# A change to a kernel

A Trainium2 kernel in raw Bass. Each change is traced through the code before it is run; then its result is given, and at the end why.

## The inputs

From the reference program:

~~~python
kernel_name = 'mk_adaln_d2_jaxref_r8_9ed50a'
~~~

The reference program's inputs, by name, type and shape:

~~~text
L0_attn_x: float32 [4, 512, 128]
L0_attn_proj_w: float32 [128, 384]
L0_attn_proj_b: float32 [384]
L0_attn_filter_time: float32 [2, 1, 256, 128]
L0_ffn_W_up: float32 [512, 128]
L0_ffn_W_down: float32 [128, 512]
L0_ffn_W_q: float32 [512, 128]
L0_ffn_keys: float32 [4, 64, 2, 64]
L0_ffn_down_embed: float32 [512, 128]
L0_ffn_up_embed: float32 [512, 128]
L0_c: float32 [4, 128]
L0_wmod: float32 [128, 768]
L1_attn_Wq: float32 [128, 2048]
L1_attn_Wk: float32 [128, 2048]
L1_attn_Wv: float32 [128, 2048]
L1_attn_Wo: float32 [1024, 128]
L1_attn_lq1: float32 [64]
L1_attn_lk1: float32 [64]
L1_attn_lq2: float32 [64]
L1_attn_lk2: float32 [64]
L1_ffn_ln_gamma: float32 [128]
L1_ffn_ln_beta: float32 [128]
L1_ffn_abel_w: float32 [128, 128]
L1_ffn_abel_b: float32 [128]
L1_ffn_moe_gate_w: float32 [128, 8]
L1_ffn_moe_gate_b: float32 [8]
L1_ffn_ew1: float32 [8, 128, 256]
L1_ffn_eb1: float32 [8, 256]
L1_ffn_ew2: float32 [8, 256, 128]
L1_ffn_eb2: float32 [8, 128]
L1_ffn_gens: float32 [3, 128, 128]
L1_ffn_gc_w: float32 [256, 1]
L1_ffn_gc_b: float32 [1]
L1_c: float32 [4, 128]
L1_wmod: float32 [128, 768]
~~~

## The kernel

This version passes the check below. Parts that the changes do not touch are left out, as marked.

~~~python
from contextlib import ExitStack
from itertools import chain
import numpy as np
import concourse.bass as bass
from concourse import mybir
from concourse.alu_op_type import AluOpType as ALU
F32 = mybir.dt.float32
BF16 = mybir.dt.bfloat16
F32R = mybir.dt.float32r
U32 = mybir.dt.uint32
ACT = mybir.ActivationFunctionType
AX = mybir.AxisListType
MAX_REDUCE = bass.bass_isa.ReduceOp.max
P = 128
B, S, D = 4, 512, 128
NT = S // P
# ... lines 17 to 20 left out
EXPERTS = 512
XROWS = EXPERTS // KEYS
H1, DH = 16, 64
PAIRS = H1 // 2
LAMBDA_INIT = 0.8
E1, HID1, K1 = 8, 256, 2
HC = HID1 // P
NROT = 3
EPS = 1e-5
MAX_SQUARINGS = 16
EXPM_THETA = 0.5
# ... lines 32 to 38 stand in the diff
    k = np.concatenate([np.arange(0, TAPS, 2), np.arange(1, TAPS, 2)])
    t = np.arange(n)
    ang = 2 * np.pi * ((k[:, None] * t[None, :]) % n) / n
    cos, sin = np.cos(ang), np.sin(ang)
# ... lines 43 to 62 left out
    small[0, 16:80] = 32.0 * np.arange(KEYS)
    small[0, 80:96] = EXPM_THETA * 2.0 ** np.arange(MAX_SQUARINGS)
    small[0, 96:113] = 2.0 ** -np.arange(MAX_SQUARINGS + 1)
    small[0, 113:130] = np.arange(MAX_SQUARINGS + 1)
# ... lines 67 to 78 stand in the diff
class Own:
    def __init__(self, engine, sem):
        self.engine, self.sem, self.n = engine, sem, 0
    def did(self, instruction):
        instruction.then_inc(self.sem, 1)
        self.n += 1
        return self.n
    def settle(self, n=None):
        self.engine.wait_ge(self.sem, self.n if n is None else n)
def beside(main, side, pace):
    due = 0.0
    for share in main:
        due += pace if share is None else share
        while side is not None and due >= 1:
            due -= 1
            if next(side, StopIteration) is StopIteration:
                side = None
    for _ in side or ():
        pass
def build(nc, a, out):
    es = ExitStack()
    with es:
        def sb(name, shape, dt=F32):
            return es.enter_context(nc.sbuf_tensor(name, shape, dt))
        def sem(name):
            return es.enter_context(nc.semaphore(name))
        bank = [es.enter_context(nc.psum_tensor(f"bank{i}", [P, 512], F32)) for i in range(8)]
        V, A, T, G, SP = nc.vector, nc.scalar, nc.tensor, nc.gpsimd, nc.sync
# ... lines 107 to 109 left out
        def carve(i, phase, shape):
            words = int(np.prod(shape[1:]))
            at = carved.get((i, phase), 0)
            carved[i, phase] = at + words
            assert at + words <= ARENA[i], (i, phase)
            names = "abcd"[:len(shape) - 1]
            v = arena[i][:, at:at + words]
            if len(shape) == 2:
                return v
            return v.rearrange(f"p ({' '.join(names)}) -> p {' '.join(names)}", **dict(zip(names, shape[1:])))
        small = sb("small", [P, 256])
        ident = sb("ident", [P, P])
        cT = [sb(f"cT{l}", [P, B]) for l in range(2)]
        wmod = [carve(0, "setup", [P, 6 * D]) for _ in range(2)]
        taps = carve(0, "setup", [P, ORDER, TAPS // P, D])
        c_filt = carve(0, "setup", [P, 3, TAPS // P, TAPS])
# ... lines 126 to 132 stand in the diff
        proj_b = sb("proj_b", [P, (ORDER + 1) * D])
        c_fwd = sb("c_fwd_sb", [P, TAPS // P, S])
        c_inv = sb("c_inv_sb", [P, S // P, TAPS])
        w_up = sb("w_up", [P, I_UP])
        w_down = sb("w_down", [P, I_UP // P, D])
        downT = sb("downT", [P, EXPERTS])
# ... lines 139 to 145 stand in the diff
        abel_w = sb("abel_w", [P, D])
        abel_b = sb("abel_b", [P, D])
        gate_w = sb("gate_w", [P, E1])
        gate_b = sb("gate_b", [P, E1])
        ew1 = sb("ew1", [P, E1, HID1])
        eb1T = sb("eb1T", [P, E1 * HC])
# ... lines 152 to 158 stand in the diff
        modT = [sb(f"modT{l}", [P, 6, B]) for l in range(2)]
        MOD_ROWS = (2, 4)
        modB = [sb(f"modB{l}", [P, B, n, D]) for l, n in enumerate(MOD_ROWS)]
        signs = silB
        gate_neg = carve(0, "setup", [P, 2, B, D])
        filt = sb("filt", [P, ORDER, 3, 2, D])
        msim = sb("msim", [P, 2, PH, KEYS])
        mpair = sb("mpair", [P, PH, XROWS, KEYS])
# ... lines 167 to 176 stand in the diff
        over = sb("xm_over", [P, MAX_SQUARINGS, NROT])
# ... lines 178 to 180 left out
        scale = sb("xm_scale", [P, NROT])
        rotT, rot = xb3[:, 0, 0, :], xb3[:, 0, 1, :]
        x1 = sb("x1", [P, NT, D])
        hT0 = sb("hT0", [P, S])
        hT1 = sb("hT1", [P, S])
# ... lines 186 to 189 left out
        xhat = [sb(f"xhat{l}", [P, NT, D]) for l in range(2)]
# ... lines 191 to 195 left out
        ex = lambda shape: carve(0, "experts", shape)
# ... lines 197 to 224 left out
        chf = chosen[:, :, :, :].rearrange("p h a b -> p h (a b)")
# ... lines 226 to 242 stand in the diff
        ltop = sb("ltop", [P, NT, TOP])
# ... lines 244 to 250 left out
        BANK_S, BANK_T, BO, BM, B6, B7 = bank[0:2], bank[2:4], bank[4], bank[5], bank[6], bank[7]
        def tiles(ap):
            return ap.rearrange("p (t d) -> p t d", t=NT)
        def rows(ap):
# ... lines 255 to 266 stand in the diff
            "ln_var", "ln_rstd", "ln_xhat", "ln_ps", "h_ready"))
        cv_proj, cv_pv, cv_fold, cv_spec, cv_kept, cv_prod, cv_inv, cv_even = (sem(n) for n in (
            "cv_proj", "cv_pv", "cv_fold", "cv_spec", "cv_kept", "cv_prod", "cv_inv", "cv_even"))
        ff_up, ff_silu, ff_sim, ff_gd, ff_simk, ff_gdk, ff_yval, ff_nb, ff_yd, ff_ep, ff_zp = (sem(n) for n in (
            "ff_up", "ff_silu", "ff_sim", "ff_gd", "ff_simk", "ff_gdk", "ff_yval", "ff_nb", "ff_yd", "ff_ep", "ff_zp"))
# ... lines 272 to 280 stand in the diff
            "mx_lg", "mx_abin", "mx_up", "mx_h1", "mx_idx", "mx_abel", "mx_lw", "mx_w", "mx_wps", "mx_wT", "mx_bias", "mx_e", "mx_free"))
        mx_dot, mx_res, mx_scaled, mx_base, mx_gin, mx_gate, mx_out = (sem(n) for n in (
            "mx_dot", "mx_res", "mx_scaled", "mx_base", "mx_gin", "mx_gate", "mx_out"))
        dve, act, pool = Own(V, dve_own), Own(A, act_own), Own(G, pool_own)
        def sync_program():
            SP.dma_start(small[:, :], a["c_small"][0:1, :].broadcast_to([P, 256])).then_inc(setup_in, 16)
            SP.dma_start(ident[:, :], a["c_ident"]).then_inc(setup_in, 16)
# ... lines 288 to 295 left out
            SP.dma_start(lam_in, a["lam"].rearrange("(o q) c -> o q c", o=1).broadcast_to([P, 4, DH])).then_inc(setup_in, 16)
            SP.dma_start(maskf, a["c_mask"]).then_inc(setup_in, 16)
# ... lines 298 to 305 left out
            SP.dma_start(downT[:, :], a["downT"]).then_inc(layer0_in, 16)
# ... lines 307 to 313 stand in the diff
            SP.dma_start(abel_w[:, :], a["abel_w"]).then_inc(layer1_in, 16)
            SP.dma_start(abel_b[:, :], a["abel_b"][0:1, :].broadcast_to([P, D])).then_inc(layer1_in, 16)
            SP.dma_start(gate_w[:, :], a["gate_w"]).then_inc(layer1_in, 16)
            SP.dma_start(gate_b[:, :], a["gate_b"][0:1, :].broadcast_to([P, E1])).then_inc(layer1_in, 16)
            SP.dma_start(ew1[:, :, :], a["ew1"].rearrange("e d h -> d e h")).then_inc(layer1_in, 16)
# ... lines 319 to 325 stand in the diff
                    SP.wait_ge(ho_x1, b + 1)
                    SP.dma_start(x0[:, :, :], a["x"][b + 1].rearrange("(t p) d -> p t d", p=P)).then_inc(x_in, 16)
                placed = out[b].rearrange("(t p) d -> p t d", p=P)
                for t in range(NT):
                    SP.wait_ge(mx_out, NT * b + t + 1)
                    SP.dma_start(placed[:, t, :], res[:, t, :]).then_inc(stored, 16)
            SP.wait_ge(stored, 16 * NT * B)
        def setup_tensor():
            T.wait_ge(setup_in, SETUP_IN)
# ... lines 335 to 340 left out
            for l in range(2):
                if l == 1:
                    T.wait_ge(mod_kept, B)
                for b in range(B):
                    T.matmul(bank[1 + b][:, :], silB[:, l, b, :], wmod[l][:, 2 * D:6 * D], start=True, stop=True).then_inc(mod_wide, 1)
# ... lines 346 to 362 left out
        def setup_scalar():
            A.wait_ge(setup_in, SETUP_IN)
# ... lines 365 to 367 left out
            A.activation(lam_s[:, :], lam_s[:, :], ACT.Exp).then_inc(lam_exp, 1)
# ... lines 369 to 375 stand in the diff
                          silT[:, :, :].rearrange("p l b -> p (l b)").unsqueeze(2).broadcast_to([P, 2 * B, P])).then_inc(sil_rows, 1)
            for b in range(B):
                V.wait_ge(mod_wide, b + 1)
                V.tensor_copy(modB[0][:, b, :, :], bank[1 + b][:, :].rearrange("p (s d) -> p s d", s=4)[:, 0::3, :]).then_inc(mod_kept, 1)
            for b in range(B):
                V.wait_ge(mod_wide, B + b + 1)
                V.tensor_copy(modB[1][:, b, :, :], bank[1 + b][:, :].rearrange("p (s d) -> p s d", s=4)).then_inc(mod_kept, 1)
# ... lines 383 to 402 left out
            V.tensor_reduce(lam_s[:, :], lam_p[:, :, :], AX.X, ALU.add).then_inc(lam_sum, 1)
# ... lines 404 to 421 left out
            for h in range(PH):
                dve.did(V.tensor_tensor(mpair[:, h, :, :],
                                        msim[:, 0, h, 0:XROWS].unsqueeze(2).broadcast_to([P, XROWS, KEYS]),
# ... lines 425 to 449 stand in the diff
        def product(i):
            return bank[i][:, 0:2 * D].rearrange("p (s d) -> p s d", s=2)
        def flat(t):
            return t[:, :, :, :].rearrange("p i s d -> p (i s) d")
        def rotations_tensor():
            def products(left, right, n):
                T.wait_ge(xm_ready, n)
                for i in range(NROT):
                    for side in range(2):
                        last = T.matmul(bank[i][:, side * D:(side + 1) * D], left[:, i, 1 - side, :], right[:, i, side, :],
# ... lines 460 to 465 stand in the diff
            products(xb2, xb, 2)
            yield
            yield
            yield from idle(3)
            products(xb3, xp, 3)
            yield from idle(3)
            yield
            products(xb3, xe, 4)
            yield from idle(3)
            yield
            for k in range(MAX_SQUARINGS):
                products(xe, xe, 5 + k)
                yield from idle(3)
            T.wait_ge(xm_ready, 5 + MAX_SQUARINGS)
            T.matmul(bank[0][:, 0:D], xe[:, 1, 0, :], xe[:, 0, 1, :], start=True, stop=True).then_inc(rot_ps, 1)
            yield
            yield
            T.wait_ge(rot_kept, 1)
            T.matmul(bank[0][:, 0:D], rotT, xe[:, 2, 0, :], start=True, stop=True).then_inc(rot_ps, 1)
            yield
            yield
            T.wait_ge(rot_kept, 2)
            T.wait_ge(ew2_in, 16)
            for j in range(E1 * HC // 4):
                for n in range(4):
                    e, c = (j * 4 + n) // HC, n % HC
                    last = T.matmul(bank[1 + j][:, n * D:(n + 1) * D], ew2T[:, e, c * P:(c + 1) * P], rot, start=True, stop=True)
                last.then_inc(ew2_ps, 1)
                yield
            T.matmul(bank[5][0:E1, 0:D], eb2T[:, :], rot, start=True, stop=True).then_inc(ew2_ps, 1)
            yield
        def rotations_gpsimd():
            G.wait_ge(xm_norm, 1)
            G.partition_all_reduce(normall[:, :], norm[:, :], P, MAX_REDUCE).then_inc(xm_all, 1)
            yield from idle(4 + 4 + 3 + 4 + 4)
            kept = [xp, xb2]
            for k in range(MAX_SQUARINGS):
                G.wait_ge(xm_ready, 5 + k)
                G.tensor_tensor(kept[k % 2][:, :, :, :].rearrange("p i s d -> p i (s d)"),
                                xe[:, :, :, :].rearrange("p i s d -> p i (s d)"),
                                keep[:, k, :].unsqueeze(2).broadcast_to([P, NROT, 2 * D]), ALU.mult).then_inc(xm_old, 1)
                yield from idle(3)
            yield from idle(4 + 5)
        def rotations_vector():
            V.wait_ge(layer1_in, LAYER1_IN)
            V.tensor_reduce(norm[:, :], xb[:, :, 0, :], AX.X, ALU.add, apply_absolute_value=True).then_inc(xm_norm, 1)
# ... lines 512 to 775 left out
        def feed_forward_scalar(b):
# ... lines 777 to 781 left out
            for t in range(NT):
# ... lines 783 to 809 left out
                A.activation(epair[:, :, :].rearrange("p h c -> p (h c)"), zpast[:, :, :].rearrange("p h c -> p (h c)"), ACT.Silu,
                             scale=gd[:, EXPERTS - 1:EXPERTS], accum_out=wpast[:, 0:1]).then_inc(ff_wp, 1)
                yield from idle(8)
        def feed_forward_gpsimd(b):
            yield from layernorm_gpsimd(0, 3 * b + 1)
            yield from idle(2 + I_UP // P)
            for t in range(NT):
# ... lines 817 to 830 left out
                G.tensor_tensor(wsum[:, EXPERTS - 1:EXPERTS], wsum[:, EXPERTS - 1:EXPERTS], wpast[:, 0:1], ALU.add).then_inc(ff_ws, 1)
                yield from idle(7)
        def feed_forward_vector(b):
# ... lines 834 to 836 left out
            for t in range(NT):
# ... lines 838 to 888 left out
                with nc.allow_low_precision(reason="counts and ranks up to 8 are exact; what is larger stays above 8"):
# ... lines 890 to 893 left out
                    V.tensor_reduce(code[:, 2:4, XROWS:], ydiff[:, 2:4, :, :], AX.X, ALU.min, apply_absolute_value=True).then_inc(ff_code, 1)
# ... lines 895 to 918 left out
        def layer0_tensor(b):
            yield from convolutions_tensor(b)
            yield from feed_forward_tensor(b)
            yield from idle(2)
            yield from transposed_tensor(0, 3 * b + 2, 3 * b + 2, B6)
        def layer0_scalar(b):
            yield from convolutions_scalar(b)
            yield from feed_forward_scalar(b)
            yield from idle(4)
        def layer0_gpsimd(b):
            yield from convolutions_gpsimd(b)
            yield from feed_forward_gpsimd(b)
            yield from layernorm_gpsimd(0, 3 * b + 2)
            yield from idle(2)
        def layer0_vector(b):
            yield from convolutions_vector(b)
# ... lines 935 to 1014 stand in the diff
                for t in range(NT):
# ... lines 1016 to 1051 stand in the diff
                T.wait_ge(at_v, H0 + 2 * g + 2)
                if mp == 0 and G0 + g:
                    T.wait_ge(at_o, G0 + g)
                T.wait_ge(at_ptv, U0 + maps[1] + 1)
                T.wait_ge(at_pta, 2 * (U0 + maps[1]) + 2)
# ... lines 1057 to 1150 stand in the diff
            dve.settle()
            dve.did(V.tensor_tensor(x1[:, :, :], x1[:, :, :], attn[:, :, :], ALU.add))
            dve.settle()
        HALF = E1 * HC
        def mixture_tensor(b):
# ... lines 1156 to 1158 left out
            T.wait_ge(at_add, PAIRS * (b + 1))
            yield from transposed_tensor(1, 2 * b + 1, b, BM)
            T.wait_ge(h_ready[1], b + 1)
# ... lines 1162 to 1166 left out
            def expand(j):
                if j >= 4:
                    T.wait_ge(mx_h1, HALF * b + j - 3)
                T.matmul(bank[j % 4][:, :], ew1[:, j // HC, (j % HC) * P:(j % HC + 1) * P], hT1[:, :], start=True, stop=True).then_inc(mx_up, 1)
# ... lines 1171 to 1209 left out
        def mixture_scalar(b):
            yield from idle(7)
            def expand(j):
                A.wait_ge(mx_up, HALF * b + j + 1)
                A.activation(h1[:, j, :], bank[j % 4][:, :], ACT.Gelu, bias=eb1T[:, j:j + 1]).then_inc(mx_h1, 1)
# ... lines 1215 to 1227 left out
            A.activation(lw[:, :, 1], lw[:, :, 1], ACT.Exp).then_inc(mx_lw, 1)
# ... lines 1229 to 1231 left out
            for t in range(NT):
# ... lines 1233 to 1237 left out
                A.activation(gate[:, t:t + 1], gate[:, t:t + 1], ACT.Tanh, scale=0.5).then_inc(mx_gate, 1)
                yield
        def mixture_gpsimd(b):
# ... lines 1241 to 1245 left out
            G.wait_ge(mx_abel, b + 1)
            G.wait_ge(mx_wT, b + 1)
            G.wait_ge(mx_bias, b + 1)
            G.tensor_tensor(xhat[1][:, :, :], abel[:, :, :], rows(gc_w[:, 0:D]), ALU.mult).then_inc(mx_dot, 1)
            G.tensor_tensor(res[:, :, :], res[:, :, :], abel[:, :, :], ALU.add).then_inc(mx_res, 1)
            for t in range(NT):
                yield
                yield
                if t == 0:
                    G.wait_ge(mx_scaled, b + 1)
                    G.tensor_tensor(res[:, :, :], res[:, :, :], x1[:, :, :], ALU.add).then_inc(mx_base, 1)
                    yield
                yield
        def mixture_vector(b):
            yield from layernorm_vector(1, 2 * b, x1)
            V.wait_ge(ln_xhat[1], 2 * b + 1)
            if b:
                V.wait_ge(stored, 16 * NT * b)
# ... lines 1264 to 1272 left out
            V.tensor_tensor(abel[:, :, :], tiles(BO[:, :]), rows(abel_b[:, :]), ALU.add).then_inc(mx_abin, 1)
# ... lines 1274 to 1305 left out
            V.tensor_copy(wdT, BM[0:E1, :]).then_inc(mx_wT, 1)
# ... lines 1307 to 1311 left out
            def close(t):
# ... lines 1313 to 1317 left out
                V.scalar_tensor_tensor(res[:, t, :], moe[:, t, :], g, res[:, t, :], ALU.mult, ALU.add).then_inc(mx_out, 1)
            for t in range(NT):
# ... lines 1320 to 1331 left out
                if t == 0:
# ... lines 1333 to 1335 left out
                    V.tensor_tensor(res[:, :, :], res[:, :, :], rows(modB[1][:, b, 3, :]), ALU.mult).then_inc(mx_scaled, 1)
# ... lines 1337 to 1355 left out
        def hand_over_scalar(b):
# ... lines 1357 to 1363 stand in the diff
            if b:
# ... lines 1365 to 1393 stand in the diff
                beside(chain(attention_gpsimd(b), mixture_gpsimd(b)), side, SHARE_MIXTURE)
        def vector_program():
            def next_batch(b):
                yield from idle(2)
                V.wait_ge(x_in, 16 * b)
# ... lines 1399 to 1405 stand in the diff
                beside(chain(attention_vector(b), mixture_vector(b)), side, SHARE_MIXTURE)
# ... lines 1407 to 1410 left out
        gpsimd_program()
# ... lines 1412 to 1418 stand in the diff
        "proj_w": i["L0_attn_proj_w"], "proj_b": i["L0_attn_proj_b"].reshape(1, -1),
        "filter": i["L0_attn_filter_time"].reshape(ORDER, TAPS, D),
# ... lines 1421 to 1427 stand in the diff
        "abel_w": i["L1_ffn_abel_w"], "abel_b": i["L1_ffn_abel_b"].reshape(1, -1),
        "gate_w": i["L1_ffn_moe_gate_w"], "gate_b": i["L1_ffn_moe_gate_b"].reshape(1, -1),
        "ew1": i["L1_ffn_ew1"], "eb1T": c(i["L1_ffn_eb1"].reshape(E1 * HC, P).T),
# ... lines 1431 to 1446 left out
~~~

## The check

Each version is built for the chip and then run in the instruction-level simulator with its race detector on. The run must end, and the outputs must be finite and agree with the reference within bounds. A version can fail by a data race, a semaphore race, a deadlock, NaN or inf, wrong values, a read of memory that it has not written, or a refusal by the build. The simulator fills memory that was never written with NaN and refuses most reads of bytes that still belong to an earlier tile.

## Change 1, to the kernel above

~~~diff
--- before.py
+++ after.py
@@ -32,7 +32,6 @@
 TAYLOR = [1.0, 1.0, 1 / 2, 1 / 6, 1 / 24, 1 / 120, 1 / 720, 1 / 5040, 1 / 40320]
 CAUSAL_FILL = -1e30
 PACE_SETUP = 0.5
-SHARE = {"scores": 0.74, "turn": 0.42, "map": 0.84, "scores_1": 0.84, "turn_2": 0, "apply": 0.84, "v": 0.42, "out": 0}
 SHARE_MIXTURE = 2.2
 def host_constants():
     n = 2 * TAPS
@@ -67,12 +66,14 @@
     small[0, 130:134] = -0.5
     small[0, 134:142] = np.arange(E1)
     q = np.arange(P)
+    causal = np.where(q[None, :] > q[:, None], CAUSAL_FILL, 0.0)
+    halves = lambda m: np.stack([np.concatenate([m[i * DH:(i + 1) * DH]] * 2) for i in range(2)], axis=1)
     return {
         "c_fwd": fwd_half.T.astype(f),
         "c_inv": inv.astype(f),
         "c_filt": filt.transpose(0, 2, 1).astype(f).copy(),
         "c_ident": np.eye(P, dtype=f),
-        "c_mask": np.where(q[None, :] > q[:, None], CAUSAL_FILL, 0.0).astype(f),
+        "c_mask": np.concatenate([halves(np.eye(P)), halves(causal)], axis=1).astype(f),
         "c_sel": sel.reshape(XROWS + KEYS, EXPERTS).astype(f),
         "c_small": small.astype(f),
     }
@@ -126,7 +127,7 @@
         w_q = carve(0, "setup", [P, 4, D])
         keysT = carve(0, "setup", [P, 4, KEYS])
         lam_in = carve(0, "setup", [P, 4, DH])
-        maskf = carve(0, "setup", [P, P])
+        maskf = carve(0, "setup", [P, 4, P])
         sel_in = carve(0, "setup", [P, EXPERTS])[0:XROWS + KEYS, :]
         x0 = sb("x0", [P, NT, D])
         proj_w = sb("proj_w", [P, (ORDER + 1) * D])
@@ -139,7 +140,9 @@
         up_e = sb("up_e", [P, EXPERTS // P, D])
         xb = carve(1, "setup", [P, NROT, 2, D])
         eb2T = sb("eb2T", [P, E1])
-        wqkT = carve(1, "setup", [P, 2, H1, D])
+        ew2T = carve(1, "setup", [P, E1, HID1])
+        wq = sb("wq", [P, 2, PAIRS, P])
+        wk = sb("wk", [P, 2, PAIRS, P])
         wv = sb("wv", [P, H1, 2 * DH])
         wo = sb("wo", [P, PAIRS, D])
         gammaT = sb("gammaT", [P, 2])
@@ -152,7 +155,7 @@
         gc_w = sb("gc_w", [P, 2 * D])
         gc_b = sb("gc_b", [P, 1])
         identb = sb("identb", [P, P], BF16)
-        mask = sb("mask", [P, P], BF16)
+        masks = sb("masks", [P, 4, P], BF16)
         sel = sb("sel", [XROWS + KEYS, EXPERTS], BF16)
         silT = sb("silT", [P, 2, B])
         silB = carve(0, "setup", [P, 2, B, P])
@@ -167,10 +170,8 @@
         lam_p = sb("lam_p", [P, 2, DH])
         lam_s = sb("lam_s", [P, 2])
         lam_row = sb("lam_row", [P, 2, DH])
-        mqk = sb("mqk", [P, H1, 2, D])
         ew2R = sb("ew2R", [P, E1, HC, D])
         eb2R = sb("eb2R", [E1, D])
-        ew2T = wqkT[:, 0, :, :].rearrange("p h d -> p (h d)").rearrange("p (e k) -> p e k", e=E1)
         xb2, xb3, xp, xe = (carve(1, "setup", [P, NROT, 2, D]) for _ in range(4))
         norm = sb("xm_norm", [P, NROT])
         normall = sb("xm_normall", [P, NROT])
@@ -226,17 +227,18 @@
         prob_all = prob[:, :, :].rearrange("p h e -> p (h e)")
         at = lambda shape: carve(1, "attention", shape)
         TRI = P * NT * (NT + 1) // 2
-        AHEAD = 2
         MAPS = 2 * H1
-        aT = [[sb(f"aT{i}{n}", [P, S], F32R) for n in ("hi", "lo")] for i in range(2)]
-        prb = [at([P, TRI]) for _ in range(AHEAD + 1)]
-        prbT = [at([P, TRI]) for _ in range(3)]
-        vv = [ex([P, NT, 2, DH]) for _ in range(2)] + [at([P, NT, 2, DH]), xhat[1][:, :, :].rearrange("p t (m c) -> p t m c", m=2)]
-        negmax, rowsum, rnorm = ([sb(f"{name}{i}", [P, NT]) for i in range(AHEAD + 1)] for name in ("negmax", "rowsum", "rnorm"))
+        UNITS = MAPS // 2
+        TURNED = 3
+        prb = [at([P, TRI]) for _ in range(4)]
+        prbT = [at([P, TRI]) for _ in range(2)] + [sb("prbT2", [P, TRI])]
+        qT = [sb(f"qT{i}", [P, S]) for i in range(2)]
+        kT = [sb("kT0", [P, S]), at([P, S])]
+        negmax, rowsum, rnorm = ([sb(f"{name}{i}", [P, NT, 2]) for i in range(2)] for name in ("negmax", "rowsum", "rnorm"))
         oT = sb("oT", [P, S])
-        hTs = [sb(f"hTs{i}", [P, S], F32R) for i in range(2)]
         h1 = carve(1, "mixture", [P, E1 * HC, S])
         res = sb("res", [P, NT, D])
+        vv = [ex([P, NT, 2, DH]) for _ in range(2)] + [r[:, :, :].rearrange("p t (m c) -> p t m c", m=2) for r in (res, xhat[1])]
         abel = oT[:, :].rearrange("p (t d) -> p t d", t=NT)
         moe = attn
         logit = sb("logit", [P, NT, E1])
@@ -255,12 +257,11 @@
             return ap.unsqueeze(1).broadcast_to([P, NT, D])
         setup_in, layer0_in, layer1_in, ew2_in, x_in, stored = (sem(n) for n in (
             "setup_in", "layer0_in", "layer1_in", "ew2_in", "x_in", "stored"))
-        SETUP_IN, LAYER0_IN, LAYER1_IN = 13 * 16, 9 * 16, 14 * 16
+        SETUP_IN, LAYER0_IN, LAYER1_IN = 13 * 16, 9 * 16, 15 * 16
         dve_own, act_own, pool_own = sem("dve_own"), sem("act_own"), sem("pool_own")
         silu_c, sil_rows, mod_wide, mod_kept, lam_sum, lam_exp, filt_ps, filt_kept, msim_ps = (sem(n) for n in (
             "silu_c", "sil_rows", "mod_wide", "mod_kept", "lam_sum", "lam_exp", "filt_ps", "filt_kept", "msim_ps"))
         ready = sem("ready")
-        qk_ps, qk_kept = sem("qk_ps"), sem("qk_kept")
         xm_norm, xm_all, xm_ready, xm_ps, xm_old, rot_ps, rot_kept, ew2_ps = (sem(n) for n in (
             "xm_norm_done", "xm_all_done", "xm_ready", "xm_ps", "xm_old", "rot_ps", "rot_kept", "ew2_ps"))
         ln_var, ln_rstd, ln_xhat, ln_ps, h_ready = ([sem(f"{n}{l}") for l in range(2)] for n in (
@@ -272,9 +273,9 @@
         ff_code, ff_codeps, ff_codeT, ff_logit, ff_rank, ff_prob, ff_mask, ff_z, ff_w, ff_wp, ff_ws, ff_wps, ff_wT, ff_o, ff_res = (sem(n) for n in (
             "ff_code", "ff_codeps", "ff_codeT", "ff_logit", "ff_rank", "ff_prob", "ff_mask", "ff_z", "ff_w", "ff_wp", "ff_ws", "ff_wps",
             "ff_wT", "ff_o", "ff_res"))
-        ho_hi, ho_h1, ho_lo, ho_x1 = (sem(n) for n in ("ho_hi", "ho_h1", "ho_lo", "ho_x1"))
-        at_map, at_hi, at_lo, at_vps, at_v, at_s, at_max, at_exp, at_rn, at_norm = (sem(n) for n in (
-            "at_map", "at_hi", "at_lo", "at_vps", "at_v", "at_s", "at_max", "at_exp", "at_rn", "at_norm"))
+        ho_h1, ho_x1 = (sem(n) for n in ("ho_h1", "ho_x1"))
+        at_q, at_k, at_qk, at_kk, at_vps, at_v, at_s, at_max, at_exp, at_rn, at_norm = (sem(n) for n in (
+            "at_q", "at_k", "at_qk", "at_kk", "at_vps", "at_v", "at_s", "at_max", "at_exp", "at_rn", "at_norm"))
         at_tr, at_ptv, at_pta, at_pv, at_o, at_wo, at_add = (sem(n) for n in (
             "at_tr", "at_ptv", "at_pta", "at_pv", "at_o", "at_wo", "at_add"))
         mx_lg, mx_abin, mx_up, mx_h1, mx_idx, mx_abel, mx_lw, mx_w, mx_wps, mx_wT, mx_bias, mx_e, mx_free = (sem(n) for n in (
@@ -307,7 +308,8 @@
             SP.dma_start(up_e[:, :, :], a["up_embed"].rearrange("(c p) d -> p c d", p=P)).then_inc(layer0_in, 16)
             SP.dma_start(xb, a["gens2"].rearrange("i t p d -> p i t d")).then_inc(layer1_in, 16)
             SP.dma_start(eb2T[:, :], a["eb2T"]).then_inc(layer1_in, 16)
-            SP.dma_start(wqkT, a["WqkT"].rearrange("p (w h d) -> p w h d", w=2, h=H1)).then_inc(layer1_in, 16)
+            SP.dma_start(wq[:, :, :, :], a["Wq"].rearrange("d (m g c) -> d m g c", m=2, g=PAIRS)).then_inc(layer1_in, 16)
+            SP.dma_start(wk[:, :, :, :], a["Wk"].rearrange("d (m g c) -> d m g c", m=2, g=PAIRS)).then_inc(layer1_in, 16)
             SP.dma_start(wv[:, :, :], a["Wv"].rearrange("d (h c) -> d h c", h=H1)).then_inc(layer1_in, 16)
             SP.dma_start(wo[:, :, :], a["Wo"].rearrange("(g p) d -> p g d", p=P)).then_inc(layer1_in, 16)
             SP.dma_start(gammaT[:, :], a["gammabetaT"]).then_inc(layer1_in, 16)
@@ -319,7 +321,6 @@
             SP.dma_start(eb1T[:, :], a["eb1T"]).then_inc(layer1_in, 16)
             SP.dma_start(gc_w[:, :], a["gc_w"][0:1, :].broadcast_to([P, 2 * D])).then_inc(layer1_in, 16)
             SP.dma_start(gc_b[:, :], a["gc_b"][0:1, :].broadcast_to([P, 1])).then_inc(layer1_in, 16)
-            SP.wait_ge(qk_kept, 2 * H1 // 4)
             SP.dma_start(ew2T, a["ew2T"].rearrange("e m k -> m e k")).then_inc(ew2_in, 16)
             for b in range(B):
                 if b + 1 < B:
@@ -369,7 +370,7 @@
         def setup_vector():
             V.wait_ge(setup_in, SETUP_IN)
             dve.did(V.tensor_copy(identb[:, :], ident[:, :]))
-            dve.did(V.tensor_copy(mask[:, :], maskf[:, :]))
+            dve.did(V.tensor_copy(masks[:, :, :], maskf[:, :, :]))
             dve.did(V.tensor_copy(sel[:, :], sel_in[:, :]))
             V.wait_ge(silu_c, 2)
             V.tensor_copy(silB[:, :, :, :].rearrange("p l b q -> p (l b) q"),
@@ -425,25 +426,6 @@
                                         msim[:, 1, h, :].unsqueeze(1).broadcast_to([P, XROWS, KEYS]), ALU.add))
             dve.settle()
             V.nop().then_inc(ready, 1)
-        QK_STEPS = 2 * H1 // 4
-        def folded_scores_tensor():
-            T.wait_ge(layer1_in, LAYER1_IN)
-            for j in range(QK_STEPS):
-                if j >= 3:
-                    T.wait_ge(qk_kept, j - 2)
-                mp, heads = j % 2, slice(4 * (j // 2), 4 * (j // 2) + 4)
-                r = slice(DH * mp, DH * mp + DH)
-                for n in range(4):
-                    last = T.matmul(bank[3 + j % 3][:, n * D:(n + 1) * D], wqkT[r, 0, heads, :][:, n, :], wqkT[r, 1, heads, :][:, n, :],
-                                    start=True, stop=True)
-                last.then_inc(qk_ps, 1)
-                yield
-        def folded_scores_scalar():
-            for j in range(QK_STEPS):
-                mp, heads = j % 2, slice(4 * (j // 2), 4 * (j // 2) + 4)
-                yield
-                A.wait_ge(qk_ps, j + 1)
-                A.activation(mqk[:, :, mp, :][:, heads, :], tiles(bank[3 + j % 3][:, :]), ACT.Copy, scale=DH ** -0.5).then_inc(qk_kept, 1)
         def idle(n):
             for _ in range(n):
                 yield
@@ -460,6 +442,7 @@
                                         start=True, stop=True)
                 last.then_inc(xm_ps, 1)
             yield from idle(4)
+            T.wait_ge(layer1_in, LAYER1_IN)
             products(xb, xb, 1)
             yield
             yield
@@ -935,80 +918,90 @@
             yield from feed_forward_vector(b)
             yield from layernorm_vector(0, 3 * b + 2, x0)
             yield from transposed_vector(0, 3 * b + 2, hT0, modT[1][:, 1, b:b + 1], modT[1][:, 0, b:b + 1], B6)
+        STEPS = ((3,), (2, 0), (1,))
+        s_at = [3 * P, 0, 0, 0]
+        place = [2, 3, 1, 0]
         p_at = [0, P, 3 * P, 6 * P]
-        s_of = [BANK_S[1][:, 0:P], BANK_S[0][:, 0:2 * P], BANK_S[1][:, P:4 * P], BANK_S[0][:, :]]
-        place = {3: 1, 2: 2, 0: 3, 1: 4}
         pt_at = [0, 4 * P, 8 * P, 7 * P]
         t_bank, t_off = [0, 1, 0, 1], [0, 0, 0, 3 * P]
-        first, second = (3, 2, 0), (1,)
-        def attention_order(b, project_map, project_v, project_out, scores, turn_1, turn_2, normalise, apply):
-            yield from project_map(0)
-            yield from project_map(1)
-            for u in range(AHEAD):
-                scores(u, first)
-                yield SHARE["scores"]
-                scores(u, second)
-                normalise(u)
-                yield SHARE["scores_1"]
-                if u + 2 < AHEAD + 1:
-                    yield from project_map(u + 2)
-            for u in range(MAPS + 1):
-                ahead = u + AHEAD < MAPS
-                if ahead:
-                    scores(u + AHEAD, first)
-                    yield SHARE["scores"]
-                if u < MAPS:
-                    turn_1(u)
-                    yield SHARE["turn"]
-                if u + AHEAD + 1 < MAPS:
-                    yield from project_map(u + AHEAD + 1)
-                if ahead:
-                    scores(u + AHEAD, second)
-                    yield SHARE["scores_1"]
-                if u < MAPS:
-                    turn_2(u)
-                if ahead:
-                    normalise(u + AHEAD)
-                yield SHARE["turn_2"]
-                if u and u % 2 == 0:
-                    apply(u // 2 - 1)
-                    yield SHARE["apply"]
-                if u < MAPS and u % 4 < 2:
-                    yield from project_v(head(u))
-                if u % 4 == 1 and u > 1:
-                    yield from project_out(u // 4 - 1)
-            yield from project_out(PAIRS - 1)
-            yield
-        def head(u):
-            return u // 4 * 2 + u % 2
-        def half(u):
-            return u // 2 % 2
+        EXPS = (0, 2, 6, 8)
+        SIDE = 6.94 / 8
+        def s_of(i, qc):
+            return BANK_S[i][:, s_at[qc]:s_at[qc] + (qc + 1) * P]
+        def attention_order(b, project_q, project_k, project_v, project_out, scores, turn, normalise, apply):
+            for j in range(2):
+                project_q(j)
+                yield 0
+                project_k(j)
+                yield 0
+            for s in range(3):
+                scores(0, s)
+                yield 0
+                normalise(0, s)
+            for j in range(UNITS):
+                more = j + 1 < UNITS
+                if more:
+                    scores(j + 1, 0)
+                yield SIDE
+                turn(2 * j, 0)
+                turn(2 * j, 1)
+                yield SIDE
+                if j + 2 < UNITS:
+                    project_q(j + 2)
+                yield SIDE
+                if more:
+                    normalise(j + 1, 0)
+                    scores(j + 1, 1)
+                yield SIDE
+                turn(2 * j, 2)
+                if j + 2 < UNITS:
+                    project_k(j + 2)
+                yield SIDE
+                turn(2 * j + 1, 0)
+                turn(2 * j + 1, 1)
+                yield SIDE
+                if j % 2 == 0:
+                    project_v(j)
+                    yield 0
+                if more:
+                    normalise(j + 1, 1)
+                    scores(j + 1, 2)
+                yield SIDE
+                turn(2 * j + 1, 2)
+                if j % 2 == 0:
+                    project_v(j + 1)
+                if j % 2 == 0 and j:
+                    project_out(j // 2 - 1)
+                yield SIDE
+                apply(j)
+                if more:
+                    normalise(j + 1, 2)
+            project_out(PAIRS - 1)
+            yield
         def skip(*_):
             return None
-        def skip_map(_):
-            yield SHARE["map"]
-        def skip_v(_):
-            yield SHARE["v"]
-        def skip_out(_):
-            yield SHARE["out"]
         def attention_tensor(b):
-            U0, H0, G0 = MAPS * b, H1 * b, PAIRS * b
+            U0, H0, G0, J0 = MAPS * b, H1 * b, PAIRS * b, UNITS * b
             free = {"m": None}
             def m_free():
                 if free["m"]:
                     T.wait_ge(*free["m"])
-            def project_map(u):
+            def project_q(j):
                 m_free()
-                T.matmul(BM[:, :], mqk[:, head(u), half(u), :], hT1[:, :], start=True, stop=True).then_inc(at_map, 1)
-                free["m"] = (at_lo, U0 + u + 1)
-                yield SHARE["map"]
+                if J0 + j >= 2:
+                    T.wait_ge(at_s, 6 * (J0 + j - 1))
+                T.matmul(BM[:, :], wq[:, j % 2, j // 2, :], hT1[:, :], start=True, stop=True).then_inc(at_q, 1)
+                free["m"] = (at_qk, J0 + j + 1)
+            def project_k(j):
+                m_free()
+                T.matmul(BM[:, :], wk[:, j % 2, j // 2, :], hT1[:, :], start=True, stop=True).then_inc(at_k, 1)
+                free["m"] = (at_kk, J0 + j + 1)
             def project_v(h):
                 m_free()
                 for t in range(NT):
                     last = T.matmul(BM[:, t * P:(t + 1) * P], hT1[:, t * P:(t + 1) * P], wv[:, h, :], start=True, stop=True)
                 last.then_inc(at_vps, 1)
                 free["m"] = (at_v, H0 + h + 1)
-                yield SHARE["v"]
             def project_out(g):
                 T.wait_ge(at_o, G0 + g + 1)
                 m_free()
@@ -1016,36 +1009,36 @@
                     last = T.matmul(BM[:, t * D:(t + 1) * D], oT[:, t * P:(t + 1) * P], wo[:, g, :], start=True, stop=True)
                 last.then_inc(at_wo, 1)
                 free["m"] = (at_add, G0 + g + 1)
-                yield SHARE["out"]
-            def scores(u, order):
-                a_hi, a_lo = aT[u % 2]
-                T.wait_ge(at_lo, U0 + u + 1)
-                for qc in order:
-                    if qc == 3 and u:
-                        T.wait_ge(at_exp, 4 * (U0 + u))
-                    if qc == 2 and u:
-                        T.wait_ge(at_exp, 4 * (U0 + u) - 1)
-                    if qc == 1:
-                        T.wait_ge(at_exp, 4 * (U0 + u) + 1)
-                    for n, (left, right) in enumerate(((a_hi, hTs[0]), (a_hi, hTs[1]), (a_lo, hTs[0]))):
-                        T.matmul(s_of[qc], left[:, qc * P:(qc + 1) * P], right[:, 0:(qc + 1) * P], start=(n == 0), stop=False)
-                    T.matmul(s_of[qc][:, qc * P:(qc + 1) * P], identb[:, :], mask[:, :], start=False, stop=True).then_inc(at_s, 1)
-            def turn(u, kcs):
-                bk = t_bank[kcs[0]]
+            def scores(j, s):
+                q, k = qT[j % 2], kT[j % 2]
+                if s == 0:
+                    T.wait_ge(at_qk, J0 + j + 1)
+                    T.wait_ge(at_kk, J0 + j + 1)
+                if J0 + j or s:
+                    T.wait_ge(at_exp, 8 * (J0 + j) + EXPS[s])
+                for qc in STEPS[s]:
+                    for i in range(2):
+                        r = slice(DH * i, DH * i + DH)
+                        T.matmul(s_of(i, qc), q[r, qc * P:(qc + 1) * P], k[r, 0:(qc + 1) * P], start=True, stop=False)
+                    for half in range(2):
+                        for i in range(2):
+                            r = slice(DH * i, DH * i + DH)
+                            last = T.matmul(s_of(i, qc)[:, qc * P:(qc + 1) * P], masks[r, half, :], masks[r, 2 + half, :], start=False, stop=(half == 1))
+                            if half == 1 and qc == STEPS[s][-1]:
+                                last.then_inc(at_s, 1)
+            def turn(u, part):
+                kcs = ((0,), (1, 3), (2,))[part]
+                if part == 0:
+                    T.wait_ge(at_norm, 2 * (J0 + u // 2) + u % 2 + 1)
+                    if U0 + u:
+                        T.wait_ge(at_pta, 2 * (U0 + u))
+                if part == 2:
+                    T.wait_ge(at_ptv, U0 + u + 1)
                 for kc in kcs:
                     for qc in range(kc, NT):
                         c = t_off[kc] + (qc - kc) * P
-                        last = T.transpose(BANK_T[bk][:, c:c + P], prb[u % (AHEAD + 1)][:, p_at[qc] + kc * P:p_at[qc] + (kc + 1) * P], ident[:, :])
+                        last = T.transpose(BANK_T[t_bank[kc]][:, c:c + P], prb[u % 4][:, p_at[qc] + kc * P:p_at[qc] + (kc + 1) * P], ident[:, :])
                 last.then_inc(at_tr, 1)
-            def turn_1(u):
-                T.wait_ge(at_norm, U0 + u + 1)
-                if u:
-                    T.wait_ge(at_pta, 2 * (U0 + u))
-                turn(u, (0,))
-                turn(u, (1, 3))
-            def turn_2(u):
-                T.wait_ge(at_ptv, U0 + u + 1)
-                turn(u, (2,))
             def apply(j):
                 g, mp = j // 2, j % 2
                 maps = (2 * j, 2 * j + 1)
@@ -1057,94 +1050,95 @@
                 for n, kc in enumerate((0, 1, 3, 2)):
                     for par, u in enumerate(maps):
                         rows_o = slice(DH * par, DH * par + DH)
-                        last = T.matmul(BO[rows_o, kc * P:S], vv[head(u) % 4][:, kc, mp, :], prbT[(U0 + u) % 3][:, pt_at[kc]:pt_at[kc] + (NT - kc) * P],
+                        last = T.matmul(BO[rows_o, kc * P:S], vv[(2 * g + par) % 4][:, kc, mp, :],
+                                        prbT[(U0 + u) % TURNED][:, pt_at[kc]:pt_at[kc] + (NT - kc) * P],
                                         start=(n == 0 and mp == 0), stop=(n == NT - 1 and mp == 1))
                 last.then_inc(at_pv, 1)
             T.wait_ge(ho_h1, b + 1)
-            T.wait_ge(ho_lo, b + 1)
-            yield from attention_order(b, project_map, project_v, project_out, scores, turn_1, turn_2, skip, apply)
+            yield from attention_order(b, project_q, project_k, project_v, project_out, scores, turn, skip, apply)
         def attention_scalar(b):
-            U0, H0, G0 = MAPS * b, H1 * b, PAIRS * b
-            def project_map(u):
-                yield SHARE["map"]
-                A.wait_ge(at_map, U0 + u + 1)
-                if U0 + u >= 2:
-                    A.wait_ge(at_s, 4 * (U0 + u - 1))
-                A.activation(aT[u % 2][0][:, :], BM[:, :], ACT.Copy).then_inc(at_hi, 1)
-            def scores(u, order):
-                buf = u % (AHEAD + 1)
-                if u >= AHEAD + 1:
-                    A.wait_ge(at_tr, 3 * (U0 + u - AHEAD))
-                for qc in order:
-                    A.wait_ge(at_max, 4 * (U0 + u) + (place[0] if qc == 2 else place[qc]))
-                    A.activation(prb[buf][:, p_at[qc]:p_at[qc] + (qc + 1) * P], s_of[qc], ACT.Exp,
-                                 bias=negmax[buf][:, qc:qc + 1], accum_out=rowsum[buf][:, qc:qc + 1]).then_inc(at_exp, 1)
-            def turn(u, kcs, n):
-                A.wait_ge(at_tr, 3 * (U0 + u) + n)
-                if U0 + u >= 3:
-                    A.wait_ge(at_pv, (U0 + u - 1) // 2)
+            U0, G0, J0 = MAPS * b, PAIRS * b, UNITS * b
+            def project_q(j):
+                A.wait_ge(at_q, J0 + j + 1)
+                A.activation(qT[j % 2][:, :], BM[:, :], ACT.Copy, scale=DH ** -0.5).then_inc(at_qk, 1)
+            def scores(j, s):
+                if s == 0:
+                    if J0 + j >= 2:
+                        A.wait_ge(at_tr, 6 * (J0 + j - 1))
+                done = 8 * (J0 + j) + EXPS[s]
+                for i in range(2):
+                    done += len(STEPS[s])
+                    A.wait_ge(at_max, done)
+                    for qc in STEPS[s]:
+                        A.activation(prb[(2 * j + i) % 4][:, p_at[qc]:p_at[qc] + (qc + 1) * P], s_of(i, qc), ACT.Exp,
+                                     bias=negmax[j % 2][:, place[qc], i:i + 1], accum_out=rowsum[j % 2][:, place[qc], i:i + 1]).then_inc(at_exp, 1)
+            def turn(u, part):
+                if part == 0:
+                    return
+                kcs = ((0,), (1, 3), (2,))[part]
+                A.wait_ge(at_tr, 3 * (U0 + u) + part + 1)
+                if U0 + u >= TURNED:
+                    A.wait_ge(at_pv, (U0 + u - TURNED) // 2 + 1)
                 size = sum(NT - kc for kc in kcs) * P
-                A.activation(prbT[(U0 + u) % 3][:, pt_at[kcs[0]]:pt_at[kcs[0]] + size], BANK_T[t_bank[kcs[0]]][:, 0:size], ACT.Copy).then_inc(at_pta, 1)
-            def turn_1(u):
-                turn(u, (1, 3), 2)
-            def turn_2(u):
-                turn(u, (2,), 3)
+                A.activation(prbT[(U0 + u) % TURNED][:, pt_at[kcs[0]]:pt_at[kcs[0]] + size], BANK_T[t_bank[kcs[0]]][:, 0:size], ACT.Copy).then_inc(at_pta, 1)
             def apply(j):
                 if j % 2 == 1:
-                    A.wait_ge(at_pv, U0 // 2 + j + 1)
+                    A.wait_ge(at_pv, J0 + j + 1)
                     if G0 + j // 2:
                         A.wait_ge(at_wo, G0 + j // 2)
                     A.activation(oT[:, :], BO[:, :], ACT.Copy).then_inc(at_o, 1)
-            yield from attention_order(b, project_map, skip_v, skip_out, scores, turn_1, turn_2, skip, apply)
+            yield from attention_order(b, project_q, skip, skip, skip, scores, turn, skip, apply)
         def attention_gpsimd(b):
-            U0 = MAPS * b
-            def normalise(u):
-                buf = u % (AHEAD + 1)
-                G.wait_ge(at_rn, U0 + u + 1)
-                for qc in range(NT):
-                    v = prb[buf][:, p_at[qc]:p_at[qc] + (qc + 1) * P]
-                    last = G.tensor_scalar(v, v, rnorm[buf][:, qc:qc + 1], 1.0, ALU.mult, ALU.mult)
-                last.then_inc(at_norm, 1)
-            yield from attention_order(b, skip_map, skip_v, skip_out, skip, skip, skip, normalise, skip)
+            J0 = UNITS * b
+            def normalise(j, s):
+                G.wait_ge(at_rn, 3 * (J0 + j) + s + 1)
+                for i in range(2):
+                    for qc in STEPS[s]:
+                        v = prb[(2 * j + i) % 4][:, p_at[qc]:p_at[qc] + (qc + 1) * P]
+                        last = G.tensor_scalar(v, v, rnorm[j % 2][:, place[qc], i:i + 1], 1.0, ALU.mult, ALU.mult)
+                    if s == 2:
+                        last.then_inc(at_norm, 1)
+            yield from attention_order(b, skip, skip, skip, skip, skip, skip, normalise, skip)
         def attention_vector(b):
-            U0, H0, G0 = MAPS * b, H1 * b, PAIRS * b
-            def project_map(u):
-                yield SHARE["map"]
-                V.wait_ge(at_hi, U0 + u + 1)
-                hi, lo = aT[u % 2]
-                V.tensor_tensor(lo[:, :], BM[:, :], hi[:, :].bitcast(F32), ALU.subtract).then_inc(at_lo, 1)
+            U0, H0, G0, J0 = MAPS * b, H1 * b, PAIRS * b, UNITS * b
+            def project_k(j):
+                V.wait_ge(at_k, J0 + j + 1)
+                V.tensor_copy(kT[j % 2][:, :], BM[:, :]).then_inc(at_kk, 1)
             def project_v(h):
-                yield SHARE["v"]
                 V.wait_ge(at_vps, H0 + h + 1)
                 if H0 + h >= 4:
                     V.wait_ge(at_pv, H0 + h // 2 * 2 - 2)
+                if b and h % 4 == 2:
+                    V.wait_ge(stored, 16 * NT * b)
                 V.tensor_tensor(vv[h % 4][:, :, :, :].rearrange("p t m c -> p t (m c)"), tiles(BM[:, :]),
                                 lam_row[:, :, :].rearrange("p m c -> p (m c)").unsqueeze(1).broadcast_to([P, NT, 2 * DH]), ALU.mult).then_inc(at_v, 1)
             def project_out(g):
-                yield SHARE["out"]
                 V.wait_ge(at_wo, G0 + g + 1)
                 if g == 0:
                     V.tensor_copy(attn[:, :, :], tiles(BM[:, :])).then_inc(at_add, 1)
                 else:
                     V.wait_ge(at_add, G0 + g)
                     V.tensor_tensor(attn[:, :, :], attn[:, :, :], tiles(BM[:, :]), ALU.add).then_inc(at_add, 1)
-            def scores(u, order):
-                buf = u % (AHEAD + 1)
-                if u >= AHEAD + 1:
-                    V.wait_ge(at_exp, 4 * (U0 + u - AHEAD))
-                for qc in order:
-                    V.wait_ge(at_s, 4 * (U0 + u) + (place[0] if qc == 2 else place[qc]))
-                    V.tensor_reduce(negmax[buf][:, qc:qc + 1], s_of[qc], AX.X, ALU.max, negate=True).then_inc(at_max, 1)
-            def turn_1(u):
-                V.wait_ge(at_tr, 3 * (U0 + u) + 1)
-                if U0 + u >= 3:
-                    V.wait_ge(at_pv, (U0 + u - 1) // 2)
-                V.tensor_copy(prbT[(U0 + u) % 3][:, 0:S], BANK_T[0][:, :]).then_inc(at_ptv, 1)
-            def normalise(u):
-                buf = u % (AHEAD + 1)
-                V.wait_ge(at_exp, 4 * (U0 + u) + 4)
-                V.reciprocal(rnorm[buf][:, :], rowsum[buf][:, :]).then_inc(at_rn, 1)
-            yield from attention_order(b, project_map, project_v, project_out, scores, turn_1, skip, normalise, skip)
+            def scores(j, s):
+                if s == 0 and J0 + j >= 2:
+                    V.wait_ge(at_exp, 8 * (J0 + j - 1))
+                for i in range(2):
+                    V.wait_ge(at_s, 6 * (J0 + j) + 2 * s + i + 1)
+                    for qc in STEPS[s]:
+                        V.tensor_reduce(negmax[j % 2][:, place[qc], i:i + 1], s_of(i, qc), AX.X, ALU.max, negate=True).then_inc(at_max, 1)
+            def turn(u, part):
+                if part == 0:
+                    V.wait_ge(at_tr, 3 * (U0 + u) + 1)
+                    if U0 + u >= TURNED:
+                        V.wait_ge(at_pv, (U0 + u - TURNED) // 2 + 1)
+                    V.tensor_copy(prbT[(U0 + u) % TURNED][:, 0:S], BANK_T[0][:, :]).then_inc(at_ptv, 1)
+            def normalise(j, s):
+                V.wait_ge(at_exp, 8 * (J0 + j) + EXPS[s + 1])
+                if s == 0 and J0 + j >= 2:
+                    V.wait_ge(at_norm, 2 * (J0 + j - 1))
+                at0, n = ((0, 1), (1, 2), (3, 1))[s]
+                V.reciprocal(rnorm[j % 2][:, at0:at0 + n, :], rowsum[j % 2][:, at0:at0 + n, :]).then_inc(at_rn, 1)
+            yield from attention_order(b, skip, project_k, project_v, project_out, scores, turn, normalise, skip)
             V.wait_ge(at_add, G0 + PAIRS)
             V.wait_ge(ho_x1, b + 1)
             dve.did(V.tensor_tensor(attn[:, :, :], attn[:, :, :], rows(modB[1][:, b, 0, :]), ALU.mult))
@@ -1357,7 +1351,6 @@
             A.wait_ge(h_ready[0], 3 * b + 3)
             if b:
                 A.wait_ge(mx_e, NT * b)
-            A.activation(hTs[0][:, :], hT0[:, :], ACT.Copy).then_inc(ho_hi, 1)
             A.activation(hT1[:, :], hT0[:, :], ACT.Copy).then_inc(ho_h1, 1)
         def hand_over_gpsimd(b):
             G.wait_ge(h_ready[0], 3 * b + 3)
@@ -1365,29 +1358,26 @@
                 G.wait_ge(mx_base, b)
             G.tensor_copy(x1[:, :, :], x0[:, :, :]).then_inc(ho_x1, 1)
         def hand_over_vector(b):
-            V.wait_ge(h_ready[0], 3 * b + 3)
-            V.wait_ge(ho_hi, b + 1)
-            V.tensor_tensor(hTs[1][:, :], hT0[:, :], hTs[0][:, :].bitcast(F32), ALU.subtract).then_inc(ho_lo, 1)
             V.wait_ge(ho_h1, b + 1)
         def tensor_program():
             setup_tensor()
             T.wait_ge(ready, 1)
             T.wait_ge(layer0_in, LAYER0_IN)
-            beside(layer0_tensor(0), chain(folded_scores_tensor(), rotations_tensor()), PACE_SETUP)
+            beside(layer0_tensor(0), rotations_tensor(), PACE_SETUP)
             for b in range(B):
                 side = chain(idle(2), layer0_tensor(b + 1)) if b + 1 < B else None
                 beside(chain(attention_tensor(b), mixture_tensor(b)), side, SHARE_MIXTURE)
         def scalar_program():
             setup_scalar()
             A.wait_ge(layer0_in, LAYER0_IN)
-            beside(layer0_scalar(0), folded_scores_scalar(), PACE_SETUP)
+            beside(layer0_scalar(0), None, PACE_SETUP)
             for b in range(B):
                 hand_over_scalar(b)
                 side = chain(idle(2), layer0_scalar(b + 1)) if b + 1 < B else None
                 beside(chain(attention_scalar(b), mixture_scalar(b)), side, SHARE_MIXTURE)
         def gpsimd_program():
             G.wait_ge(setup_in, SETUP_IN)
-            beside(layer0_gpsimd(0), chain(idle(QK_STEPS), rotations_gpsimd()), PACE_SETUP)
+            beside(layer0_gpsimd(0), rotations_gpsimd(), PACE_SETUP)
             for b in range(B):
                 hand_over_gpsimd(b)
                 side = chain(idle(2), layer0_gpsimd(b + 1)) if b + 1 < B else None
@@ -1399,7 +1389,7 @@
                 yield from layer0_vector(b)
             setup_vector()
             V.wait_ge(layer0_in, LAYER0_IN)
-            beside(layer0_vector(0), chain(idle(QK_STEPS), rotations_vector()), PACE_SETUP)
+            beside(layer0_vector(0), rotations_vector(), PACE_SETUP)
             for b in range(B):
                 hand_over_vector(b)
                 side = next_batch(b + 1) if b + 1 < B else None
@@ -1412,7 +1402,6 @@
 def _layout(i):
     c = np.ascontiguousarray
     head_major = lambda w: c(w.reshape(D, 2, H1, DH).transpose(0, 2, 1, 3).reshape(D, 2 * H1 * DH))
-    width_first = lambda w: w.reshape(D, 2, H1, DH).transpose(1, 3, 2, 0).reshape(2 * DH, H1 * D)
     g = i["L1_ffn_gens"]
     return {
         "x": i["L0_attn_x"], "cT0": c(i["L0_c"].T), "cT1": c(i["L1_c"].T), "wmod0": i["L0_wmod"], "wmod1": i["L1_wmod"],
@@ -1421,7 +1410,7 @@
         "W_upT": c(i["L0_ffn_W_up"].T), "W_downT": c(i["L0_ffn_W_down"].T), "W_q": i["L0_ffn_W_q"],
         "keysT": c(i["L0_ffn_keys"].transpose(2, 0, 3, 1).reshape(2 * PH * PN, KEYS)),
         "downT": c(i["L0_ffn_down_embed"].T), "up_embed": i["L0_ffn_up_embed"],
-        "WqkT": c(np.concatenate([width_first(i["L1_attn_Wq"]), width_first(i["L1_attn_Wk"])], axis=1)), "Wv": head_major(i["L1_attn_Wv"]),
+        "Wq": i["L1_attn_Wq"], "Wk": i["L1_attn_Wk"], "Wv": head_major(i["L1_attn_Wv"]),
         "Wo": i["L1_attn_Wo"],
         "lam": c(np.stack([i["L1_attn_lq1"], i["L1_attn_lk1"], i["L1_attn_lq2"], i["L1_attn_lk2"]])),
         "gammabetaT": c(np.stack([i["L1_ffn_ln_gamma"], i["L1_ffn_ln_beta"]], axis=1)),
~~~

### Trace

1. Hunks in order.
- SHARE is removed.
- c_mask becomes [P,4,P], so `maskf` grows by 384 words in arena 0, and `masks` (bf16) replaces `mask`.
- `wqkT` and `mqk` are replaced by `wq` and `wk`; `ew2T` gets its own carve in arena 1.
- aT and hTs are replaced by qT and kT. prb has 4 slots and prbT 3. negmax, rowsum and rnorm become [P,NT,2] in two slots. vv[2] moves onto `res`.
- LAYER1_IN becomes 15*16; qk_*, ho_hi and ho_lo disappear; at_q, at_k, at_qk and at_kk appear.
- `SP.wait_ge(qk_kept, ...)` goes and folded_scores is removed; T gets a layer1_in wait in rotations.
- The attention order and its engine programs are rewritten over pairs of maps (units); hand-over loses the V subtraction; the layout passes Wq and Wk.

2. Mask values. `halves(m)` stacks, for each half, the same 64 rows twice, giving [128,2,128], so partitions 0-63 and 64-127 carry equal data. `masks[r, half, :]` against `masks[r, 2 + half, :]` sums eye[k,:]ᵀ·causal[k,:] over 64 values of k; two halves give the full causal tile. Closed.

3. Arena 1. TRI is 1280 words. Attention before: 6·1280+512 = 8192. After: prb 5120, two prbT 2560, one kT 512, again 8192. Setup falls from 7936 to 768+2048+3072 = 5888. The arena 0 setup total depends on TAPS and ORDER, and its limit is left out, so it cannot be formed. Separate SBUF: out go mqk 4096, aT 2048 and hTs 1024, 7168 words; in come wq and wk 4096, prbT2 1280, qT 1024 and kT0 512, which is 6912. The masks add 192 words and the statistics 12. Net, this falls by 52 words.

4. layer1_in. Before, the DMAs are xb, eb2T, wqkT, wv, wo, gammaT, abel_w, abel_b, gate_w, gate_b, ew1, eb1T, gc_w, gc_b: 14. One became two, so 15 matches. T now waits before `products(xb, xb, 1)`, and every wq/wk read comes later on T.

5. ew2T without the SP wait. The old wait protected the alias with wqkT; the new carve has no earlier tenant. T reads it after `T.wait_ge(ew2_in, 16)`. Attention tenants of those bytes are written only after at_s, at_k or at_tr from T, issued after those matmuls, and the Trainium skill states that MATMULs complete in program order. Closed.

6. Projections. "d (m g c)" puts columns m·1024+g·128+c in wq, so `wq[:, j % 2, j // 2, :]` yields heads 2g and 2g+1 on partitions 0-63 and 64-127. The old `width_first` used the same (2,H1,DH) order. The DH**-0.5 scale moved to qT. For unit 2, T waits `at_s >= 6`, which ends unit 0's reads of qT[0] and kT[0]. BM alternates through m_free: at_qk after q, at_kk after k.

7. Score banks. Head i uses bank i and only row half i, so row tiles never share a bank within scores. Steps: qc 3 takes 0:4P; qc 2 takes 0:3P and qc 0 takes 3P:4P; qc 1 takes 0:2P. Could qc 0's start clear qc 2's bits in mid-group? qc 2's two mask halves finish first in the loop, so nothing is lost. at_s rises twice per step: 6 per unit. V's wait 6J+2s+i+1 is exact, because the increment sits on the last qc's half 1.

8. Reuse of score banks. J=0: step 1 waits at_exp 2, step 2 waits 6; J=1 step 0 waits 8. A makes 2, 4 and 2 exps per step, agreeing with EXPS (0,2,6,8). A's `done` values in unit 0 are 1,2; 4,6; 7,8, equal to V's at_max counts after each head. V and A therefore never touch one bank together. Last unit J=63: base 504, final 512 = 8·64.

9. Statistics. place gives qc3→0, qc2→1, qc0→2, qc1→3; the reciprocal slices 0:1, 1:3 and 3:4 match STEPS. Is rnorm overwritten early? At unit 2, V waits at_norm 2, so unit 0 is normalised. negmax reuse waits at_exp 8. rowsum: A's exp of unit 2 waits at_max, emitted by V after unit 0's reciprocals on a strict FIFO engine. Closed.

10. prb and turning. Unit 2 rewrites prb[0] and prb[1] after `at_tr >= 6`, all of unit 0. at_norm is raised per head at s==2, so map u waits 2J+i+1 correctly. BANK_T[0] part 2 waits at_ptv; the next map's part 0 waits at_pta 2(U0+u), covering both A copies. prbT: u=3 waits at_pv 1 (maps 0,1 applied); u=2j+1 waits at_pv j, and apply(j-1) precedes it. No cycle there.

11. Deadlock in attention_order. T's scores(j+1,0) needs the exps of unit j, issued earlier. turn(2j,0) needs normalise(j,2), issued at the end of the previous iteration or in the preamble. project_q(j+2) needs at_s 6(j+1), complete by then. project_v(4) waits at_pv 2, with applies 0 to 3 already issued. project_out(0) at j=2 follows A's apply(1). Every wait points backwards.

12. vv[2] on res. For b ≥ 1, V waits `stored` 64·b before h%4==2; SP can reach that, since batch b-1's mx_out is already issued. In mixture, V has passed at_add G0+PAIRS, so T's apply reads of vv[2] are done before res is written again. vv[3] on xhat[1] is unchanged.

13. Removed ho_lo. Previously T could not enter attention until V reached hand-over. Now T waits only ho_h1, from A after `h_ready[0] >= 3b+3`. Which PSUM reads by V did ho_lo cover? Banks 0-4 are still covered, since scores wait at_kk and apply waits at_v, both from V inside attention. Only `project_q(0)` and `project_k(0)` into BM, bank[5], are exposed: at b=0 to V's copy of the rotated eb2 out of `bank[5][0:E1, 0:D]`.

14. Is that copy before h_ready in V's stream? The side lasts about 76 yields, at pace 0.5 about 152 main yields. layer0's length is left out. A hint: attention gives 16·6.94 ≈ 111 shares and mixture adds 2.2 per yield to carry one layer0, suggesting a main of more than 152. The side also became 8 steps shorter. If so, the copy precedes V's last h_ready increment, and FIFO order closes it. For b ≥ 1, BM's visible late user `V.tensor_copy(wdT, BM[0:E1, :])` precedes mx_wT, which G awaits before mx_dot, upstream of the gating and of A's hand-over.

15. Other hand-over duties. V's `V.wait_ge(ho_h1, b + 1)` keeps hT0 from being rewritten while A reads it. `beside(layer0_scalar(0), None, ...)` handles None. The other engines drop the same 8 steps together.

16. Weighing. Counts, slots and layouts agree. The riskiest new access is `project_q(0)` writing bank 5 without a V signal; it closes through h_ready if the rotations finish inside layer0, as the pacing suggests. Arena 0's extra 384 words are the other unseen quantity. The forecast is a pass.

Verdict before the run: it passes the check (chance of passing: 77 in 100).

### Result

The version passed the check. It also gave the right result on a Trainium2 chip.

## Why change 1 passed

A near version failed with a data race:

~~~text
PsumBankConflict: PSUM bank conflict (core 0): Activation READ(bank0) and the earlier DVE READ(bank0) both use PSUM bank 0, partitions 0-31, and nothing orders them: the earlier instruction is DVE instruction #451 and engine Activation is only synchronized with DVE instructions through #450.
Prior Instruction I-7507 : DVE TensorReduce out=[dt.float32@negmax0_set+4:[[8, 128], [1, 1]]] in=[dt.float32@bank0_set+384:[[512, 128], [1, 128]]] op=AluOpType.max axis=AxisListType.X negate=True  update:S[at_max]++1
[cut]
~~~

From that version to this one:

~~~diff
--- before.py
+++ after.py
@@ -1068,7 +1068,7 @@
                 done = 8 * (J0 + j) + EXPS[s]
                 for i in range(2):
+                    done += len(STEPS[s])
+                    A.wait_ge(at_max, done)
                     for qc in STEPS[s]:
-                        done += 1
-                        A.wait_ge(at_max, done)
                         A.activation(prb[(2 * j + i) % 4][:, p_at[qc]:p_at[qc] + (qc + 1) * P], s_of(i, qc), ACT.Exp,
                                      bias=negmax[j % 2][:, place[qc], i:i + 1], accum_out=rowsum[j % 2][:, place[qc], i:i + 1]).then_inc(at_exp, 1)
~~~

The easiest place to break is step 1 of a unit. `STEPS` puts qc 2 and qc 0 there, and `s_of` lays them in one bank per head: columns 0 to 383 and 384 to 511 of bank i. V reduces both, then A exponentiates both. PSUM is guarded by bank and quadrant, not by column: the Trainium skill (PSUM) says two engines in one bank and quadrant collide, two reads included.

A therefore may not start on qc 2 while V still reduces qc 0. `done += len(STEPS[s])` and `A.wait_ge(at_max, done)` stand before the inner loop, so in unit 0 A waits for 4 before head 0 of step 1 and for 6 before head 1. V has then left that bank; of the two score banks it can be working only in the other. V returns after an at_s that T raises only behind its at_exp wait.

The near version raised `done` by 1 inside the loop and waited for 3. The message shows the loss: the DVE reduce reads `bank0_set+384` and writes `negmax0_set+4`, which is qc 0 of head 0 (`place[0]` is 2), while Activation is ordered only through #450 and reads bank0. The Activation instruction is not printed; it is likely the Exp of qc 2. The rule comes from the skill page and the message.

The trace in hindsight. The forecast was right. Step 8 decided it: the values 1,2; 4,6; 7,8 recount, and they put each wait after V's last reduce of that head's bank. The recounts also hold for the 52-word fall, 15 transfers, 6 at_s and 8 at_exp per unit, 76 side yields and about 111 shares.

Steps 13 and 14 rest on left-out lines: V's copy of the rotated eb2 from bank 5, the length of layer0, and the path from mx_wT to the hand-over. The pass settles the build's space doubt and, for the simulated schedule, bank 5. Step 16 named that bank the riskiest access; the near run points instead at the bank shared in step 1.

To carry over. When one step's score blocks are packed into a single PSUM bank and pass from VectorE to ScalarE, check that ScalarE's wait counts every VectorE read of that bank in the step, not only the read of its own columns.
